# Embedding sum moved from the Vector engine into PSUM on TensorE, with paced gathers and part of one table fetched from the SP queue

A Trainium2 kernel in raw Bass, reviewed for correctness before it was run.

## The reference

~~~python
import numpy as np
import jax
import jax.numpy as jnp
def _softmax(x, axis=-1):
    return jax.nn.softmax(x, axis=axis)
def _gelu(x):
    return jax.nn.gelu(x, approximate=True)
def _silu(x):
    return jax.nn.silu(x)
def _sigmoid(x):
    return jax.nn.sigmoid(x)
def _layernorm(x, axis=-1, eps=1e-05):
    m = jnp.mean(x, axis=axis, keepdims=True)
    v = jnp.var(x, axis=axis, keepdims=True)
    return (x - m) / jnp.sqrt(v + eps)
def _scatter_add(tgt, idx, src, axis=0):
    return tgt.at[idx].add(src)
def _segment_sum(src, seg, n):
    return jax.ops.segment_sum(src, seg, n)
kernel_name = 'mk_rec_standalone_d1_rec_r8_31b990'
def setup_inputs(seed: int=0):
    np.random.seed(seed)
    _w = jnp.asarray
    def _rec_inputs():
        import jax
        import jax.numpy as jnp
        _rk = jax.random.key(seed)
        r_numerical = 8.7408e-05 + 1.0001 * jax.random.normal(jax.random.fold_in(_rk, 1), (512, 13), jnp.float32)
        r_cat_features = jnp.stack([jax.random.randint(jax.random.fold_in(jax.random.fold_in(_rk, 2), 0), (512,), 2, 6250, jnp.int32), jax.random.randint(jax.random.fold_in(jax.random.fold_in(_rk, 2), 1), (512,), 0, 49998, jnp.int32), jax.random.randint(jax.random.fold_in(jax.random.fold_in(_rk, 2), 2), (512,), 0, 49999, jnp.int32), jax.random.randint(jax.random.fold_in(jax.random.fold_in(_rk, 2), 3), (512,), 0, 6250, jnp.int32), jax.random.randint(jax.random.fold_in(jax.random.fold_in(_rk, 2), 4), (512,), 0, 49999, jnp.int32), jax.random.randint(jax.random.fold_in(jax.random.fold_in(_rk, 2), 5), (512,), 0, 6250, jnp.int32), jax.random.randint(jax.random.fold_in(jax.random.fold_in(_rk, 2), 6), (512,), 0, 6250, jnp.int32), jax.random.randint(jax.random.fold_in(jax.random.fold_in(_rk, 2), 7), (512,), 1, 49998, jnp.int32), jax.random.randint(jax.random.fold_in(jax.random.fold_in(_rk, 2), 8), (512,), 0, 49991, jnp.int32), jax.random.randint(jax.random.fold_in(jax.random.fold_in(_rk, 2), 9), (512,), 0, 49998, jnp.int32), jax.random.randint(jax.random.fold_in(jax.random.fold_in(_rk, 2), 10), (512,), 2, 49999, jnp.int32), jax.random.randint(jax.random.fold_in(jax.random.fold_in(_rk, 2), 11), (512,), 1, 49998, jnp.int32), jax.random.randint(jax.random.fold_in(jax.random.fold_in(_rk, 2), 12), (512,), 0, 6250, jnp.int32), jax.random.randint(jax.random.fold_in(jax.random.fold_in(_rk, 2), 13), (512,), 2, 49998, jnp.int32), jax.random.randint(jax.random.fold_in(jax.random.fold_in(_rk, 2), 14), (512,), 1, 6250, jnp.int32), jax.random.randint(jax.random.fold_in(jax.random.fold_in(_rk, 2), 15), (512,), 0, 49998, jnp.int32), jax.random.randint(jax.random.fold_in(jax.random.fold_in(_rk, 2), 16), (512,), 0, 6250, jnp.int32), jax.random.randint(jax.random.fold_in(jax.random.fold_in(_rk, 2), 17), (512,), 0, 49997, jnp.int32), jax.random.randint(jax.random.fold_in(jax.random.fold_in(_rk, 2), 18), (512,), 1, 6250, jnp.int32), jax.random.randint(jax.random.fold_in(jax.random.fold_in(_rk, 2), 19), (512,), 1, 49996, jnp.int32), jax.random.randint(jax.random.fold_in(jax.random.fold_in(_rk, 2), 20), (512,), 0, 6250, jnp.int32), jax.random.randint(jax.random.fold_in(jax.random.fold_in(_rk, 2), 21), (512,), 2, 49998, jnp.int32), jax.random.randint(jax.random.fold_in(jax.random.fold_in(_rk, 2), 22), (512,), 0, 6250, jnp.int32), jax.random.randint(jax.random.fold_in(jax.random.fold_in(_rk, 2), 23), (512,), 0, 6250, jnp.int32), jax.random.randint(jax.random.fold_in(jax.random.fold_in(_rk, 2), 24), (512,), 2, 6250, jnp.int32), jax.random.randint(jax.random.fold_in(jax.random.fold_in(_rk, 2), 25), (512,), 0, 49999, jnp.int32)], axis=0)
        return (r_numerical, r_cat_features)
    r_numerical, r_cat_features = _rec_inputs()
    def _L0_rec_setup():
        import jax, jax.numpy as jnp
        import numpy as np
        B, T, V, D, NN = (4096, 26, 6250, 128, 13)
        HID = [256, 128, 1]
        def _glorot(key, shape):
            fan_in, fan_out = (shape[0], shape[1])
            std = np.sqrt(2.0 / (fan_in + fan_out))
            return jax.random.normal(key, shape, jnp.float32) * std
        key = jax.random.key(seed)
        ks = jax.random.split(key, 12)
        inp = {}
        inp['numerical'] = jax.random.normal(ks[0], (B, NN), jnp.float32)
        inp['cat_features'] = jax.random.randint(ks[1], (T, B), 0, V, dtype=jnp.int32)
        inp['tables'] = jax.random.normal(ks[2], (T, V, D), jnp.float32) * 0.01
        inp['w_wide'] = _glorot(ks[3], (NN, 1))
        inp['b_wide'] = jax.random.normal(ks[4], (1,), jnp.float32) * np.sqrt(1.0)
        din = NN + T * D
        inp['W1'] = _glorot(ks[5], (din, HID[0]))
        inp['b1'] = jax.random.normal(ks[6], (HID[0],), jnp.float32) * np.sqrt(1.0 / HID[0])
        inp['W2'] = _glorot(ks[7], (HID[0], HID[1]))
        inp['b2'] = jax.random.normal(ks[8], (HID[1],), jnp.float32) * np.sqrt(1.0 / HID[1])
        inp['W3'] = _glorot(ks[9], (HID[1], HID[2]))
        inp['b3'] = jax.random.normal(ks[10], (HID[2],), jnp.float32) * np.sqrt(1.0 / HID[2])
        return inp
    _L0_rec_all = _L0_rec_setup()
    _L0_rec_in = {k: v for k, v in _L0_rec_all.items() if k in ('tables', 'w_wide', 'b_wide', 'W1', 'b1', 'W2', 'b2', 'W3', 'b3')}
    del _L0_rec_all
    return {'r_numerical': r_numerical, 'r_cat_features': r_cat_features, 'L0_rec_tables': _L0_rec_in['tables'], 'L0_rec_w_wide': _L0_rec_in['w_wide'], 'L0_rec_b_wide': _L0_rec_in['b_wide'], 'L0_rec_W1': _L0_rec_in['W1'], 'L0_rec_b1': _L0_rec_in['b1'], 'L0_rec_W2': _L0_rec_in['W2'], 'L0_rec_b2': _L0_rec_in['b2'], 'L0_rec_W3': _L0_rec_in['W3'], 'L0_rec_b3': _L0_rec_in['b3']}
def reference(r_numerical, r_cat_features, L0_rec_tables, L0_rec_w_wide, L0_rec_b_wide, L0_rec_W1, L0_rec_b1, L0_rec_W2, L0_rec_b2, L0_rec_W3, L0_rec_b3):
    import jax
    import jax.numpy as jnp
    def _L0_rec_ref(numerical, cat_features, tables, w_wide, b_wide, W1, b1, W2, b2, W3, b3):
        import jax, jax.numpy as jnp
        import numpy as np
        B, T, V, D, NN = (4096, 26, 6250, 128, 13)
        HID = [256, 128, 1]
        def _glorot(key, shape):
            fan_in, fan_out = (shape[0], shape[1])
            std = np.sqrt(2.0 / (fan_in + fan_out))
            return jax.random.normal(key, shape, jnp.float32) * std
        emb = jax.vmap(lambda tab, idx: tab[idx])(tables, cat_features)
        emb_btd = jnp.transpose(emb, (1, 0, 2))
        wide_num = jax.nn.relu(numerical @ w_wide + b_wide)
        cat_sum = jnp.sum(emb_btd, axis=1)
        linear_output = cat_sum + wide_num
        x = jnp.concatenate([numerical, emb_btd.reshape(numerical.shape[0], T * D)], axis=1)
        x = jax.nn.relu(x @ W1 + b1)
        x = jax.nn.relu(x @ W2 + b2)
        dnn_output = x @ W3 + b3
        return jax.nn.sigmoid(dnn_output + linear_output)
    y = _L0_rec_ref(r_numerical, r_cat_features, L0_rec_tables, L0_rec_w_wide, L0_rec_b_wide, L0_rec_W1, L0_rec_b1, L0_rec_W2, L0_rec_b2, L0_rec_W3, L0_rec_b3)
    return y
_drawn_inputs = setup_inputs
def setup_inputs(seed=0):
    import zlib
    import numpy as np
    out = dict(_drawn_inputs(seed))
    spreads = {}
    factors = {'L0_rec_b1': 3.356, 'L0_rec_b2': 3.5}
    for name, (base, spread) in spreads.items():
        noise = np.random.default_rng([zlib.crc32(name.encode()), seed]).standard_normal(out[name].shape)
        drawn = base * np.exp(spread * noise) if base else spread * noise
        out[name] = jnp.asarray(drawn.astype(out[name].dtype))
    for name, factor in factors.items():
        out[name] = (out[name] * factor).astype(out[name].dtype)
    return out
~~~

## The kernel before

This version passed the check below.

~~~python
from contextlib import ExitStack
import concourse.bass as bass
from concourse import mybir
F32 = mybir.dt.float32
I32 = mybir.dt.int32
ALU = mybir.AluOpType
ACT = mybir.ActivationFunctionType
P = 128
LATE = 2
SLOTS = 4
W1_CUTS = [0, 2, 8, 17, 26]
def build(nc, num, cat, tables, w_wide, b_wide, W1, b1, W2, b2, W3, b3, out):
    B, NUM = num.shape
    T, V, D = tables.shape
    H1, H2 = W2.shape
    CH = B // P
    KH = H1 // P
    K0 = NUM + 1
    BODY = T - LATE
    TILES = LATE * CH
    WHOLE = 16 * CH
    assert B == CH * P and D == P and H2 == P and KH == 2 and T * CH <= P and W1_CUTS[-1] == T
    rows = tables.rearrange("t v d -> (t v) d")
    ctx = ExitStack()
    with ctx:
        def sb(name, shape, dt=F32):
            return ctx.enter_context(nc.sbuf_tensor(name, shape, dt))
        def bank(name):
            return ctx.enter_context(nc.psum_tensor(name, [P, 512], F32))
        def sem(name):
            return ctx.enter_context(nc.semaphore(name))
        def chunk(c):
            return slice(c * P, (c + 1) * P)
        first_cat = sb("first_cat", [P, 1], I32)
        first_lim = sb("first_lim", [P, 1])
        first_neg = sb("first_neg", [P, 1])
        first_row = sb("first_row", [P, 1], I32)
        cat_sb = sb("cat_sb", [T * CH, P], I32)
        cat_lim = sb("cat_lim", [T * CH, P])
        cat_neg = sb("cat_neg", [T * CH, P])
        cat_row = sb("cat_row", [T * CH, P])
        base = sb("base", [P, T, CH], I32)
        row_idx = sb("row_idx", [P, T * CH], I32)
        ident = sb("ident", [P, P])
        w1 = sb("w1", [P, T, H1])
        w1_num = sb("w1_num", [NUM, H1])
        vec_rows = sb("vec_rows", [KH + 2, P])
        vec_cols = sb("vec_cols", [P, KH + 2])
        b1_col, b2_col, w3_col = vec_cols[:, 0:KH], vec_cols[:, KH:KH + 1], vec_cols[:, KH + 1:KH + 2]
        ones = sb("ones", [P, D])
        w3_wide = sb("w3_wide", [P, D])
        w_wide_sb = sb("w_wide_sb", [K0, 1])
        w2 = sb("w2", [P, KH, H2])
        b3_sb = sb("b3_sb", [P, 1])
        table_warm = sb("table_warm", [1, 1])
        num_sb = sb("num_sb", [P, CH, K0])
        num_t = sb("num_t", [K0, B])
        wide = sb("wide", [P, CH])
        emb = sb("emb", [P, T, CH, D])
        emb_t = sb("emb_t", [P, SLOTS, B])
        late_t = sb("late_t", [P, TILES, P])
        emb_sum = sb("emb_sum", [P, B])
        h1 = sb("h1", [P, KH, B])
        h2 = sb("h2", [H2, B])
        y = sb("y", [P, CH, D])
        first_layer = [bank(f"first_layer{k}") for k in range(KH)]
        turn = [bank(f"turn{i}") for i in range(2)]
        mlp = [bank(f"mlp{i}") for i in range(2)]
        final = [bank(f"final{i}") for i in range(2)]
        idx_bank, num_bank = mlp
        wide_bank, vec_bank = final
        first_loaded = sem("first_loaded")
        cat_loaded = sem("cat_loaded")
        num_loaded = sem("num_loaded")
        w1_num_loaded = sem("w1_num_loaded")
        small_loaded = sem("small_loaded")
        w1_loaded = [sem(f"w1_loaded{i}") for i in range(len(W1_CUTS) - 1)]
        ident_steps = sem("ident_steps")
        base_ready = sem("base_ready")
        ones_ready = sem("ones_ready")
        vecs_ready = sem("vecs_ready")
        w3_ready = sem("w3_ready")
        first_steps = sem("first_steps")
        cat_steps = sem("cat_steps")
        index_turned = sem("index_turned")
        rows_ready = sem("rows_ready")
        num_turned = sem("num_turned")
        num_copied = sem("num_copied")
        wide_done = sem("wide_done")
        vecs_turned = sem("vecs_turned")
        wide_ready = sem("wide_ready")
        gathered = [sem(f"gathered{t}") for t in range(BODY)]
        turned = sem("turned")
        copied = sem("copied")
        added = sem("added")
        used = sem("used")
        late_gathered = [sem(f"late_gathered{n}") for n in range(TILES)]
        late_turned = sem("late_turned")
        late_copied = sem("late_copied")
        h1_low_done = sem("h1_low_done")
        h1_high_done = sem("h1_high_done")
        h1_low_ready = sem("h1_low_ready")
        h1_high_ready = sem("h1_high_ready")
        h2_done = sem("h2_done")
        h2_ready = sem("h2_ready")
        final_done = sem("final_done")
        y_ready = sem("y_ready")
        stored = sem("stored")
        SMALL = 7
        block = ctx.enter_context(nc.Block())
        @block.sync
        def _(sp):
            with nc.allow_non_contiguous_dma(reason="one index for each partition"):
                sp.dma_start(first_cat[:, :], cat[0:1, 0:P].rearrange("a p -> p a")).then_inc(first_loaded, 16)
            for i, loaded in enumerate(w1_loaded):
                lo, hi = W1_CUTS[i], W1_CUTS[i + 1]
                sp.dma_start(w1[:, lo:hi, :], W1[NUM + lo * D:NUM + hi * D, :].rearrange("(t d) n -> d t n", d=D)
                             ).then_inc(loaded, 16)
            for c in range(CH):
                sp.wait_ge(y_ready, c + 1)
                sp.dma_start(out[chunk(c), :], y[:, c, :]).then_inc(stored, 16)
            sp.wait_ge(stored, 16 * CH)
        @block.gpsimd
        def _(gp):
            nc.gpsimd.memset(ident[:, :], 0.0).then_inc(ident_steps, 1)
            gp.wait_ge(ident_steps, 1)
            nc.gpsimd.affine_select(out=ident[:, :], in_=ident[:, :], compare_op=ALU.not_equal, fill=1.0,
                                    base=0, pattern=[[-1, P]], channel_multiplier=1).then_inc(ident_steps, 1)
            nc.gpsimd.iota(base[:, :, :], pattern=[[V, T], [0, CH]], base=0,
                           channel_multiplier=0).then_inc(base_ready, 1)
            def gather(t, c, index, landed):
                nc.gpsimd.indirect_dma_start(emb[:, t, c, :], None, rows, bass.IndirectOffsetOnAxis(ap=index, axis=0)
                                             ).then_inc(landed, 16)
            def column(t, c):
                return row_idx[:, t * CH + c:t * CH + c + 1]
            gp.wait_ge(first_steps, 3)
            gather(0, 0, first_row[:, :], gathered[0])
            gp.wait_ge(rows_ready, 1)
            for t in range(BODY):
                for c in range(CH):
                    if t + c > 0:
                        gather(t, c, column(t, c), gathered[t])
            for c in range(CH):
                for g in range(LATE):
                    gather(BODY + g, c, column(BODY + g, c), late_gathered[c * LATE + g])
        @block.tensor
        def _(pe):
            pe.wait_ge(ident_steps, 2)
            pe.wait_ge(cat_steps, 3)
            nc.tensor.transpose(idx_bank[:, 0:T * CH], cat_row[:, :],
                                ident[0:T * CH, 0:T * CH]).then_inc(index_turned, 1)
            pe.wait_ge(num_loaded, 16)
            pe.wait_ge(ones_ready, 1)
            for c in range(CH):
                mm = nc.tensor.transpose(num_bank[0:K0, chunk(c)], num_sb[:, c, :], ident[:, :])
            mm.then_inc(num_turned, 1)
            pe.wait_ge(num_copied, 1)
            pe.wait_ge(w1_num_loaded, 16)
            for k in range(KH):
                nc.tensor.matmul(first_layer[k][:, :], w1_num[:, chunk(k)], num_t[0:NUM, :], start=True, stop=True)
            pe.wait_ge(small_loaded, 16 * SMALL)
            for c in range(CH):
                mm = nc.tensor.matmul(wide_bank[:, c:c + 1], num_t[:, chunk(c)], w_wide_sb[:, :],
                                      start=True, stop=True)
            mm.then_inc(wide_done, 1)
            nc.tensor.transpose(vec_bank[:, 0:KH + 2], vec_rows[:, :],
                                ident[0:KH + 2, 0:KH + 2]).then_inc(vecs_turned, 1)
            def turn_table(t):
                pe.wait_ge(gathered[t], WHOLE)
                if t >= 2:
                    pe.wait_ge(added, t - 1)
                for c in range(CH):
                    mm = nc.tensor.transpose(turn[t % 2][:, chunk(c)], emb[:, t, c, :], ident[:, :])
                mm.then_inc(turned, 1)
            def sum_table(t):
                if t in W1_CUTS:
                    pe.wait_ge(w1_loaded[W1_CUTS.index(t)], 16)
                pe.wait_ge(copied, t + 1)
                for k in range(KH):
                    mm = nc.tensor.matmul(first_layer[k][:, :], w1[:, t, chunk(k)], emb_t[:, t % SLOTS, :],
                                          start=False, stop=False, skip_group_check=True)
                mm.then_inc(used, 1)
            turn_table(0)
            for t in range(1, BODY):
                turn_table(t)
                sum_table(t - 1)
            def turn_tile(n):
                c, g = divmod(n, LATE)
                pe.wait_ge(late_gathered[n], 16)
                if n < 2:
                    pe.wait_ge(added, BODY - 1 + n)
                else:
                    pe.wait_ge(late_copied, n - 1)
                nc.tensor.transpose(turn[n % 2][:, 0:P], emb[:, BODY + g, c, :], ident[:, :]
                                    ).then_inc(late_turned, 1)
            def add_tile(n):
                c, g = divmod(n, LATE)
                nc.tensor.matmul(final[c % 2][:, 0:D], ident[:, :], emb[:, BODY + g, c, :],
                                 start=False, stop=False, skip_group_check=True)
            def sum_tile(n):
                c, g = divmod(n, LATE)
                pe.wait_ge(late_copied, n + 1)
                for k, (done, ready) in enumerate([(h1_low_done, h1_low_ready), (h1_high_done, h1_high_ready)]):
                    if c >= 1 and g == 0:
                        pe.wait_ge(ready, c)
                    mm = nc.tensor.matmul(first_layer[k][:, chunk(c)], w1[:, BODY + g, chunk(k)], late_t[:, n, :],
                                          start=False, stop=False, skip_group_check=True)
                    if g == LATE - 1:
                        mm.then_inc(done, 1)
            def add_body(c):
                if c == 0:
                    pe.wait_ge(added, BODY)
                    pe.wait_ge(wide_ready, 1)
                    pe.wait_ge(vecs_ready, 1)
                if c >= 2:
                    pe.wait_ge(y_ready, c - 1)
                nc.tensor.matmul(final[c % 2][:, 0:D], emb_sum[:, chunk(c)], ident[:, :],
                                 start=True, stop=False, skip_group_check=True)
            def layer2(c):
                for k, ready in enumerate([h1_low_ready, h1_high_ready]):
                    pe.wait_ge(ready, c + 1)
                    mm = nc.tensor.matmul(mlp[c % 2][:, 0:P], w2[:, k, :], h1[:, k, chunk(c)],
                                          start=(k == 0), stop=(k == KH - 1))
                mm.then_inc(h2_done, 1)
            def layer3(c):
                pe.wait_ge(h2_ready, c + 1)
                if c == 0:
                    pe.wait_ge(w3_ready, 1)
                nc.tensor.matmul(final[c % 2][:, 0:D], h2[:, chunk(c)], w3_wide[:, :],
                                 start=False, stop=True, skip_group_check=True).then_inc(final_done, 1)
            turn_tile(0)
            sum_table(BODY - 1)
            for c in range(CH):
                n = c * LATE
                if c >= 1:
                    turn_tile(n)
                    layer2(c - 1)
                add_body(c)
                add_tile(n)
                sum_tile(n)
                turn_tile(n + 1)
                if c >= 1:
                    layer3(c - 1)
                add_tile(n + 1)
                sum_tile(n + 1)
            layer2(CH - 1)
            layer3(CH - 1)
        @block.vector
        def _(dve):
            nc.vector.memset(num_sb[:, :, NUM:K0], 1.0).then_inc(ones_ready, 1)
            nc.vector.memset(ones[:, :], 1.0).then_inc(ones_ready, 1)
            dve.wait_ge(first_loaded, 16)
            nc.vector.tensor_scalar(first_lim[:, :], first_cat[:, :], float(-V), float(V - 1), ALU.max, ALU.min
                                    ).then_inc(first_steps, 1)
            dve.wait_ge(cat_loaded, 16)
            nc.vector.tensor_scalar(cat_lim[:, :], cat_sb[:, :], float(-V), float(V - 1), ALU.max, ALU.min
                                    ).then_inc(cat_steps, 1)
            dve.wait_ge(first_steps, 1)
            nc.vector.tensor_scalar(first_neg[:, :], first_lim[:, :], 0.0, float(V), ALU.is_lt, ALU.mult
                                    ).then_inc(first_steps, 1)
            dve.wait_ge(cat_steps, 1)
            nc.vector.tensor_scalar(cat_neg[:, :], cat_lim[:, :], 0.0, float(V), ALU.is_lt, ALU.mult
                                    ).then_inc(cat_steps, 1)
            dve.wait_ge(first_steps, 2)
            nc.vector.tensor_tensor(first_row[:, :], first_neg[:, :], first_lim[:, :], ALU.add
                                    ).then_inc(first_steps, 1)
            dve.wait_ge(cat_steps, 2)
            nc.vector.tensor_tensor(cat_row[:, :], cat_neg[:, :], cat_lim[:, :], ALU.add).then_inc(cat_steps, 1)
            dve.wait_ge(base_ready, 1)
            dve.wait_ge(index_turned, 1)
            nc.vector.tensor_tensor(row_idx[:, :], idx_bank[:, 0:T * CH], base[:, :, :].rearrange("p t c -> p (t c)"),
                                    ALU.add).then_inc(rows_ready, 1)
            dve.wait_ge(num_turned, 1)
            nc.vector.tensor_copy(num_t[:, :], num_bank[0:K0, :]).then_inc(num_copied, 1)
            dve.wait_ge(wide_done, 1)
            dve.wait_ge(small_loaded, 16 * SMALL)
            nc.vector.tensor_scalar(wide[:, :], wide_bank[:, 0:CH], 0.0, b3_sb[:, 0:1], ALU.max, ALU.add
                                    ).then_inc(wide_ready, 1)
            dve.wait_ge(vecs_turned, 1)
            nc.vector.tensor_copy(vec_cols[:, :], vec_bank[:, 0:KH + 2]).then_inc(vecs_ready, 1)
            dve.wait_ge(vecs_ready, 1)
            dve.wait_ge(ones_ready, 2)
            nc.vector.tensor_scalar(w3_wide[:, :], ones[:, :], w3_col, None, ALU.mult).then_inc(w3_ready, 1)
            for t in range(BODY):
                dve.wait_ge(copied, t + 1)
                if t == 0:
                    nc.vector.tensor_copy(emb_sum[:, :], turn[0][:, :]).then_inc(added, 1)
                else:
                    dve.wait_ge(added, t)
                    nc.vector.tensor_tensor(emb_sum[:, :], turn[t % 2][:, :], emb_sum[:, :], ALU.add
                                            ).then_inc(added, 1)
            def relu_h1_high(c):
                dve.wait_ge(h1_high_done, c + 1)
                nc.vector.tensor_scalar(h1[:, 1, chunk(c)], first_layer[1][:, chunk(c)], b1_col[:, 1:2], 0.0,
                                        ALU.add, ALU.max).then_inc(h1_high_ready, 1)
            def relu_h2(c):
                dve.wait_ge(h2_done, c + 1)
                nc.vector.tensor_scalar(h2[:, chunk(c)], mlp[c % 2][:, 0:P], b2_col, 0.0, ALU.add, ALU.max
                                        ).then_inc(h2_ready, 1)
            for c in range(CH):
                relu_h1_high(c)
                relu_h2(c)
        @block.scalar
        def _(act):
            act.dma_start(cat_sb[:, :], cat.rearrange("t (c p) -> (t c) p", p=P)).then_inc(cat_loaded, 16)
            act.wait_ge(ones_ready, 1)
            act.dma_start(num_sb[:, :, 0:NUM], num.rearrange("(c p) k -> p c k", p=P)).then_inc(num_loaded, 16)
            act.dma_start(w1_num[:, :], W1[0:NUM, :]).then_inc(w1_num_loaded, 16)
            act.dma_start(w_wide_sb[0:NUM, :], w_wide).then_inc(small_loaded, 16)
            act.dma_start(w_wide_sb[NUM:K0, :], b_wide.unsqueeze(0)).then_inc(small_loaded, 16)
            act.dma_start(b3_sb[:, :], b3.partition_broadcast(P)).then_inc(small_loaded, 16)
            act.dma_start(vec_rows[0:KH, :], b1.rearrange("(k p) -> k p", p=P)).then_inc(small_loaded, 16)
            act.dma_start(vec_rows[KH:KH + 1, :], b2.unsqueeze(0)).then_inc(small_loaded, 16)
            act.dma_start(vec_rows[KH + 1:KH + 2, :], W3.rearrange("p a -> a p")).then_inc(small_loaded, 16)
            act.dma_start(w2[:, :, :], W2.rearrange("(k p) n -> p k n", p=P)).then_inc(small_loaded, 16)
            act.wait_ge(ident_steps, 2)
            nc.scalar.activation(table_warm[:, :], ident[0:1, 0:1], ACT.Sigmoid)
            for t in range(BODY):
                act.wait_ge(turned, t + 1)
                if t >= SLOTS:
                    act.wait_ge(used, t - SLOTS + 1)
                nc.scalar.copy(emb_t[:, t % SLOTS, :], turn[t % 2][:, :]).then_inc(copied, 1)
            def copy_tile(n):
                act.wait_ge(late_turned, n + 1)
                nc.scalar.copy(late_t[:, n, :], turn[n % 2][:, 0:P]).then_inc(late_copied, 1)
            def relu_h1_low(c):
                act.wait_ge(h1_low_done, c + 1)
                nc.scalar.activation(h1[:, 0, chunk(c)], first_layer[0][:, chunk(c)], ACT.Relu,
                                     bias=b1_col[:, 0:1]).then_inc(h1_low_ready, 1)
            def squash(c):
                act.wait_ge(final_done, c + 1)
                nc.scalar.activation(y[:, c, :], final[c % 2][:, 0:D], ACT.Sigmoid,
                                     bias=wide[:, c:c + 1]).then_inc(y_ready, 1)
            act.wait_ge(vecs_ready, 1)
            act.wait_ge(wide_ready, 1)
            for c in range(CH):
                copy_tile(c * LATE)
                copy_tile(c * LATE + 1)
                relu_h1_low(c)
                if c >= 1:
                    squash(c - 1)
            squash(CH - 1)
_NAMES = ["r_numerical", "r_cat_features", "L0_rec_tables", "L0_rec_w_wide", "L0_rec_b_wide", "L0_rec_W1",
          "L0_rec_b1", "L0_rec_W2", "L0_rec_b2", "L0_rec_W3", "L0_rec_b3"]
def kernel(**inputs):
    import numpy as np
    import concourse.bacc as bacc
    from concourse import mybir
    from concourse.bass_utils import run_bass_kernel_spmd
    nc = bacc.Bacc("TRN2", target_bir_lowering=False, num_devices=1)
    arrays, args = {}, []
    for name in _NAMES:
        a = np.ascontiguousarray(inputs[name])
        arrays[f"in_{name}"] = a
        args.append(nc.dram_tensor(f"in_{name}", a.shape, mybir.dt.from_np(a.dtype), kind="ExternalInput").ap())
    shape = (inputs["r_numerical"].shape[0], inputs["L0_rec_tables"].shape[2])
    args.append(nc.dram_tensor("out", shape, mybir.dt.float32, kind="ExternalOutput").ap())
    build(nc, *args)
    result = run_bass_kernel_spmd(nc, [arrays], core_ids=[0])
    return result.results[0]["out"]
~~~

## The change

The change takes the running embedding sum off the Vector engine: an identity matmul per table accumulates it in one PSUM bank, `total`, which the late tiles, layer 3 and the sigmoid then share. Two 128-row tiles of table 0 leave the Pool gather queue and are fetched row by row from SP, using byte offsets loaded into registers, so table 0 moves late in `ORDER`. The Pool gathers are paced so that only a few are in flight. The small `wide` and bias-column results move into a spare bank, `misc`, and the ACT tail runs `squash(c - 1)` before `relu_h1_low(c)`.

~~~diff
--- before.py
+++ after.py
@@ -2,13 +2,17 @@
 import concourse.bass as bass
 from concourse import mybir
 F32 = mybir.dt.float32
 I32 = mybir.dt.int32
+U8 = mybir.dt.uint8
 ALU = mybir.AluOpType
 ACT = mybir.ActivationFunctionType
 P = 128
 LATE = 2
 SLOTS = 4
+AHEAD = 5
+BY_SYNC = [(0, 2), (0, 3)]
+REGS = 32
 W1_CUTS = [0, 2, 8, 17, 26]
 def build(nc, num, cat, tables, w_wide, b_wide, W1, b1, W2, b2, W3, b3, out):
     B, NUM = num.shape
     T, V, D = tables.shape
@@ -17,11 +21,17 @@
     KH = H1 // P
     K0 = NUM + 1
     BODY = T - LATE
     TILES = LATE * CH
-    WHOLE = 16 * CH
+    ROW = D * 4
     assert B == CH * P and D == P and H2 == P and KH == 2 and T * CH <= P and W1_CUTS[-1] == T
+    ORDER = [*range(1, BODY - 3), 0, *range(BODY - 3, BODY)]
+    assert len(ORDER) == BODY and all(t == 0 for t, c in BY_SYNC)
+    BODY_TILES = [(0, 0)] + [(t, c) for t in ORDER for c in range(CH) if (t, c) != (0, 0) and (t, c) not in BY_SYNC]
+    def by_pool(t):
+        return sum((t, c) not in BY_SYNC for c in range(CH))
     rows = tables.rearrange("t v d -> (t v) d")
+    row_bytes = tables.bitcast(U8).rearrange("t v d -> t (v d)")
     ctx = ExitStack()
     with ctx:
         def sb(name, shape, dt=F32):
             return ctx.enter_context(nc.sbuf_tensor(name, shape, dt))
@@ -38,8 +48,9 @@
         cat_sb = sb("cat_sb", [T * CH, P], I32)
         cat_lim = sb("cat_lim", [T * CH, P])
         cat_neg = sb("cat_neg", [T * CH, P])
         cat_row = sb("cat_row", [T * CH, P])
+        cat_byte = sb("cat_byte", [T * CH, P], I32)
         base = sb("base", [P, T, CH], I32)
         row_idx = sb("row_idx", [P, T * CH], I32)
         ident = sb("ident", [P, P])
         w1 = sb("w1", [P, T, H1])
@@ -58,18 +69,17 @@
         wide = sb("wide", [P, CH])
         emb = sb("emb", [P, T, CH, D])
         emb_t = sb("emb_t", [P, SLOTS, B])
         late_t = sb("late_t", [P, TILES, P])
-        emb_sum = sb("emb_sum", [P, B])
         h1 = sb("h1", [P, KH, B])
         h2 = sb("h2", [H2, B])
         y = sb("y", [P, CH, D])
         first_layer = [bank(f"first_layer{k}") for k in range(KH)]
         turn = [bank(f"turn{i}") for i in range(2)]
         mlp = [bank(f"mlp{i}") for i in range(2)]
-        final = [bank(f"final{i}") for i in range(2)]
+        total, misc = bank("total"), bank("misc")
         idx_bank, num_bank = mlp
-        wide_bank, vec_bank = final
+        wide_cols, vec_place = misc[:, 0:CH], misc[:, CH:CH + KH + 2]
         first_loaded = sem("first_loaded")
         cat_loaded = sem("cat_loaded")
         num_loaded = sem("num_loaded")
         w1_num_loaded = sem("w1_num_loaded")
@@ -83,17 +93,18 @@
         first_steps = sem("first_steps")
         cat_steps = sem("cat_steps")
         index_turned = sem("index_turned")
         rows_ready = sem("rows_ready")
+        bytes_ready = sem("bytes_ready")
+        fetched = {tile: sem(f"fetched{tile[0]}_{tile[1]}") for tile in BY_SYNC}
         num_turned = sem("num_turned")
         num_copied = sem("num_copied")
         wide_done = sem("wide_done")
         vecs_turned = sem("vecs_turned")
         wide_ready = sem("wide_ready")
-        gathered = [sem(f"gathered{t}") for t in range(BODY)]
+        gathered = {t: sem(f"gathered{t}") for t in ORDER}
         turned = sem("turned")
         copied = sem("copied")
-        added = sem("added")
         used = sem("used")
         late_gathered = [sem(f"late_gathered{n}") for n in range(TILES)]
         late_turned = sem("late_turned")
         late_copied = sem("late_copied")
@@ -115,8 +126,18 @@
             for i, loaded in enumerate(w1_loaded):
                 lo, hi = W1_CUTS[i], W1_CUTS[i + 1]
                 sp.dma_start(w1[:, lo:hi, :], W1[NUM + lo * D:NUM + hi * D, :].rearrange("(t d) n -> d t n", d=D)
                              ).then_inc(loaded, 16)
+            sp.wait_ge(bytes_ready, 1)
+            for t, c in BY_SYNC:
+                for lo in range(0, P, REGS):
+                    regs = [sp.alloc_register(f"at{c}_{lo + i}") for i in range(REGS)]
+                    sp.load(regs, cat_byte[t * CH + c:t * CH + c + 1, lo:lo + REGS])
+                    for i in range(REGS):
+                        at = sp.snap(regs[i], donate=True, min_val=0, max_val=(V - 1) * ROW)
+                        sp.dma_start(emb[lo + i:lo + i + 1, t, c, :].bitcast(U8), row_bytes[t:t + 1, bass.ds(at, ROW)]
+                                     ).then_inc(fetched[t, c], 16)
+                    del at, regs
             for c in range(CH):
                 sp.wait_ge(y_ready, c + 1)
                 sp.dma_start(out[chunk(c), :], y[:, c, :]).then_inc(stored, 16)
             sp.wait_ge(stored, 16 * CH)
@@ -135,15 +156,25 @@
                 return row_idx[:, t * CH + c:t * CH + c + 1]
             gp.wait_ge(first_steps, 3)
             gather(0, 0, first_row[:, :], gathered[0])
             gp.wait_ge(rows_ready, 1)
-            for t in range(BODY):
-                for c in range(CH):
-                    if t + c > 0:
-                        gather(t, c, column(t, c), gathered[t])
-            for c in range(CH):
-                for g in range(LATE):
-                    gather(BODY + g, c, column(BODY + g, c), late_gathered[c * LATE + g])
+            landed = 0
+            last_tile = {t: max(k for k, tile in enumerate(BODY_TILES) if tile[0] == t) for t in ORDER if t != 0}
+            ends = sorted((k, t) for t, k in last_tile.items())
+            def pace(k, landed):
+                while landed < len(ends) and ends[landed][0] <= k - AHEAD:
+                    landed += 1
+                    if landed == len(ends) or ends[landed][0] > k - AHEAD:
+                        t = ends[landed - 1][1]
+                        gp.wait_ge(gathered[t], 16 * by_pool(t))
+                return landed
+            for k, (t, c) in enumerate(BODY_TILES[1:], start=1):
+                landed = pace(k, landed)
+                gather(t, c, column(t, c), gathered[t])
+            for n in range(TILES):
+                c, g = divmod(n, LATE)
+                landed = pace(len(BODY_TILES) + n, landed)
+                gather(BODY + g, c, column(BODY + g, c), late_gathered[n])
         @block.tensor
         def _(pe):
             pe.wait_ge(ident_steps, 2)
             pe.wait_ge(cat_steps, 3)
@@ -159,64 +190,62 @@
             for k in range(KH):
                 nc.tensor.matmul(first_layer[k][:, :], w1_num[:, chunk(k)], num_t[0:NUM, :], start=True, stop=True)
             pe.wait_ge(small_loaded, 16 * SMALL)
             for c in range(CH):
-                mm = nc.tensor.matmul(wide_bank[:, c:c + 1], num_t[:, chunk(c)], w_wide_sb[:, :],
+                mm = nc.tensor.matmul(wide_cols[:, c:c + 1], num_t[:, chunk(c)], w_wide_sb[:, :],
                                       start=True, stop=True)
             mm.then_inc(wide_done, 1)
-            nc.tensor.transpose(vec_bank[:, 0:KH + 2], vec_rows[:, :],
+            nc.tensor.transpose(vec_place, vec_rows[:, :],
                                 ident[0:KH + 2, 0:KH + 2]).then_inc(vecs_turned, 1)
-            def turn_table(t):
-                pe.wait_ge(gathered[t], WHOLE)
-                if t >= 2:
-                    pe.wait_ge(added, t - 1)
+            def turn_table(step):
+                t = ORDER[step]
+                pe.wait_ge(gathered[t], 16 * by_pool(t))
+                if step >= 2:
+                    pe.wait_ge(copied, step - 1)
                 for c in range(CH):
-                    mm = nc.tensor.transpose(turn[t % 2][:, chunk(c)], emb[:, t, c, :], ident[:, :])
+                    if (t, c) in BY_SYNC:
+                        pe.wait_ge(fetched[t, c], 16 * P)
+                    mm = nc.tensor.transpose(turn[step % 2][:, chunk(c)], emb[:, t, c, :], ident[:, :])
                 mm.then_inc(turned, 1)
-            def sum_table(t):
-                if t in W1_CUTS:
-                    pe.wait_ge(w1_loaded[W1_CUTS.index(t)], 16)
-                pe.wait_ge(copied, t + 1)
+            def wait_w1(t, seen=set()):
+                part = max(i for i, lo in enumerate(W1_CUTS) if lo <= t)
+                if part not in seen:
+                    pe.wait_ge(w1_loaded[part], 16)
+                    seen.add(part)
+            def sum_table(step):
+                t = ORDER[step]
+                nc.tensor.matmul(total[:, :], ident[:, :], emb[:, t, :, :], start=(step == 0), stop=False,
+                                 skip_group_check=True)
+                wait_w1(t)
+                pe.wait_ge(copied, step + 1)
                 for k in range(KH):
-                    mm = nc.tensor.matmul(first_layer[k][:, :], w1[:, t, chunk(k)], emb_t[:, t % SLOTS, :],
+                    mm = nc.tensor.matmul(first_layer[k][:, :], w1[:, t, chunk(k)], emb_t[:, step % SLOTS, :],
                                           start=False, stop=False, skip_group_check=True)
                 mm.then_inc(used, 1)
-            turn_table(0)
-            for t in range(1, BODY):
-                turn_table(t)
-                sum_table(t - 1)
+            for step in range(BODY):
+                turn_table(step)
+                sum_table(step)
             def turn_tile(n):
                 c, g = divmod(n, LATE)
                 pe.wait_ge(late_gathered[n], 16)
                 if n < 2:
-                    pe.wait_ge(added, BODY - 1 + n)
+                    pe.wait_ge(copied, BODY - 1 + n)
                 else:
                     pe.wait_ge(late_copied, n - 1)
                 nc.tensor.transpose(turn[n % 2][:, 0:P], emb[:, BODY + g, c, :], ident[:, :]
                                     ).then_inc(late_turned, 1)
-            def add_tile(n):
-                c, g = divmod(n, LATE)
-                nc.tensor.matmul(final[c % 2][:, 0:D], ident[:, :], emb[:, BODY + g, c, :],
-                                 start=False, stop=False, skip_group_check=True)
             def sum_tile(n):
                 c, g = divmod(n, LATE)
+                nc.tensor.matmul(total[:, chunk(c)], ident[:, :], emb[:, BODY + g, c, :],
+                                 start=False, stop=False, skip_group_check=True)
                 pe.wait_ge(late_copied, n + 1)
                 for k, (done, ready) in enumerate([(h1_low_done, h1_low_ready), (h1_high_done, h1_high_ready)]):
                     if c >= 1 and g == 0:
                         pe.wait_ge(ready, c)
                     mm = nc.tensor.matmul(first_layer[k][:, chunk(c)], w1[:, BODY + g, chunk(k)], late_t[:, n, :],
                                           start=False, stop=False, skip_group_check=True)
                     if g == LATE - 1:
                         mm.then_inc(done, 1)
-            def add_body(c):
-                if c == 0:
-                    pe.wait_ge(added, BODY)
-                    pe.wait_ge(wide_ready, 1)
-                    pe.wait_ge(vecs_ready, 1)
-                if c >= 2:
-                    pe.wait_ge(y_ready, c - 1)
-                nc.tensor.matmul(final[c % 2][:, 0:D], emb_sum[:, chunk(c)], ident[:, :],
-                                 start=True, stop=False, skip_group_check=True)
             def layer2(c):
                 for k, ready in enumerate([h1_low_ready, h1_high_ready]):
                     pe.wait_ge(ready, c + 1)
                     mm = nc.tensor.matmul(mlp[c % 2][:, 0:P], w2[:, k, :], h1[:, k, chunk(c)],
@@ -225,24 +254,19 @@
             def layer3(c):
                 pe.wait_ge(h2_ready, c + 1)
                 if c == 0:
                     pe.wait_ge(w3_ready, 1)
-                nc.tensor.matmul(final[c % 2][:, 0:D], h2[:, chunk(c)], w3_wide[:, :],
+                nc.tensor.matmul(total[:, chunk(c)], h2[:, chunk(c)], w3_wide[:, :],
                                  start=False, stop=True, skip_group_check=True).then_inc(final_done, 1)
-            turn_tile(0)
-            sum_table(BODY - 1)
             for c in range(CH):
                 n = c * LATE
+                turn_tile(n)
                 if c >= 1:
-                    turn_tile(n)
                     layer2(c - 1)
-                add_body(c)
-                add_tile(n)
                 sum_tile(n)
                 turn_tile(n + 1)
                 if c >= 1:
                     layer3(c - 1)
-                add_tile(n + 1)
                 sum_tile(n + 1)
             layer2(CH - 1)
             layer3(CH - 1)
         @block.vector
@@ -269,27 +293,20 @@
             dve.wait_ge(base_ready, 1)
             dve.wait_ge(index_turned, 1)
             nc.vector.tensor_tensor(row_idx[:, :], idx_bank[:, 0:T * CH], base[:, :, :].rearrange("p t c -> p (t c)"),
                                     ALU.add).then_inc(rows_ready, 1)
+            nc.vector.tensor_scalar(cat_byte[:, :], cat_row[:, :], float(ROW), None, ALU.mult).then_inc(bytes_ready, 1)
             dve.wait_ge(num_turned, 1)
             nc.vector.tensor_copy(num_t[:, :], num_bank[0:K0, :]).then_inc(num_copied, 1)
             dve.wait_ge(wide_done, 1)
             dve.wait_ge(small_loaded, 16 * SMALL)
-            nc.vector.tensor_scalar(wide[:, :], wide_bank[:, 0:CH], 0.0, b3_sb[:, 0:1], ALU.max, ALU.add
+            nc.vector.tensor_scalar(wide[:, :], wide_cols, 0.0, b3_sb[:, 0:1], ALU.max, ALU.add
                                     ).then_inc(wide_ready, 1)
             dve.wait_ge(vecs_turned, 1)
-            nc.vector.tensor_copy(vec_cols[:, :], vec_bank[:, 0:KH + 2]).then_inc(vecs_ready, 1)
+            nc.vector.tensor_copy(vec_cols[:, :], vec_place).then_inc(vecs_ready, 1)
             dve.wait_ge(vecs_ready, 1)
             dve.wait_ge(ones_ready, 2)
             nc.vector.tensor_scalar(w3_wide[:, :], ones[:, :], w3_col, None, ALU.mult).then_inc(w3_ready, 1)
-            for t in range(BODY):
-                dve.wait_ge(copied, t + 1)
-                if t == 0:
-                    nc.vector.tensor_copy(emb_sum[:, :], turn[0][:, :]).then_inc(added, 1)
-                else:
-                    dve.wait_ge(added, t)
-                    nc.vector.tensor_tensor(emb_sum[:, :], turn[t % 2][:, :], emb_sum[:, :], ALU.add
-                                            ).then_inc(added, 1)
             def relu_h1_high(c):
                 dve.wait_ge(h1_high_done, c + 1)
                 nc.vector.tensor_scalar(h1[:, 1, chunk(c)], first_layer[1][:, chunk(c)], b1_col[:, 1:2], 0.0,
                                         ALU.add, ALU.max).then_inc(h1_high_ready, 1)
@@ -314,13 +331,13 @@
             act.dma_start(vec_rows[KH + 1:KH + 2, :], W3.rearrange("p a -> a p")).then_inc(small_loaded, 16)
             act.dma_start(w2[:, :, :], W2.rearrange("(k p) n -> p k n", p=P)).then_inc(small_loaded, 16)
             act.wait_ge(ident_steps, 2)
             nc.scalar.activation(table_warm[:, :], ident[0:1, 0:1], ACT.Sigmoid)
-            for t in range(BODY):
-                act.wait_ge(turned, t + 1)
-                if t >= SLOTS:
-                    act.wait_ge(used, t - SLOTS + 1)
-                nc.scalar.copy(emb_t[:, t % SLOTS, :], turn[t % 2][:, :]).then_inc(copied, 1)
+            for step in range(BODY):
+                act.wait_ge(turned, step + 1)
+                if step >= SLOTS:
+                    act.wait_ge(used, step - SLOTS + 1)
+                nc.scalar.copy(emb_t[:, step % SLOTS, :], turn[step % 2][:, :]).then_inc(copied, 1)
             def copy_tile(n):
                 act.wait_ge(late_turned, n + 1)
                 nc.scalar.copy(late_t[:, n, :], turn[n % 2][:, 0:P]).then_inc(late_copied, 1)
             def relu_h1_low(c):
@@ -328,18 +345,18 @@
                 nc.scalar.activation(h1[:, 0, chunk(c)], first_layer[0][:, chunk(c)], ACT.Relu,
                                      bias=b1_col[:, 0:1]).then_inc(h1_low_ready, 1)
             def squash(c):
                 act.wait_ge(final_done, c + 1)
-                nc.scalar.activation(y[:, c, :], final[c % 2][:, 0:D], ACT.Sigmoid,
+                nc.scalar.activation(y[:, c, :], total[:, chunk(c)], ACT.Sigmoid,
                                      bias=wide[:, c:c + 1]).then_inc(y_ready, 1)
             act.wait_ge(vecs_ready, 1)
             act.wait_ge(wide_ready, 1)
             for c in range(CH):
                 copy_tile(c * LATE)
                 copy_tile(c * LATE + 1)
-                relu_h1_low(c)
                 if c >= 1:
                     squash(c - 1)
+                relu_h1_low(c)
             squash(CH - 1)
 _NAMES = ["r_numerical", "r_cat_features", "L0_rec_tables", "L0_rec_w_wide", "L0_rec_b_wide", "L0_rec_W1",
           "L0_rec_b1", "L0_rec_W2", "L0_rec_b2", "L0_rec_W3", "L0_rec_b3"]
 def kernel(**inputs):
~~~

## The check

The check is the build for the chip, then a run in the instruction-level simulator with its race detector on. The run must end, and the outputs must be finite and agree with the reference within bounds. The ways it can end:

A. it passes
B. a data race: two accesses to the same memory (SBUF, PSUM or DRAM) that nothing orders, a PSUM bank conflict among them
C. a semaphore race: a wait that different increments can meet, or an increment or clear that is not ordered with a wait and can change what the wait sees
D. deadlock or hang: instructions wait on each other for ever, whether the build finds the cycle, the simulator stops, or the run times out
E. NaN or inf turns up in an output or on the way
F. wrong values: finite, but they differ from the reference by more than the check allows
G. a read of memory that was never written or still holds another tile's data, or an access out of bounds
H. the build refuses the kernel: no space, an operand or instruction that the hardware rules do not allow, or a check of the builder such as low-precision accumulation
I. the chip stops the program with an error

## The review, before the run

The sizes are CH=4, BODY=24, TILES=8, ROW=512. PSUM holds `first_layer` x2, `turn` x2, `mlp` x2, `total` and `misc`, which makes eight banks, so space is not a problem.

**PSUM bank sharing (most doubtful).** The old kernel kept two engines off one bank everywhere. `final` alternated, `wide_bank` and `vec_bank` were separate, and `first_layer` still has `pe.wait_ge(ready, c)` although its chunks are disjoint. The PSUM page of the Trainium skill says that two engines in one bank and 32-partition quadrant collide even at disjoint columns. Two places now lack this order.

- `total`: in trip c≥1 PE runs `layer3(c - 1)`, which raises `final_done` to c. It then runs `sum_tile(n + 1)`, whose first instruction writes `total[:, chunk(c)]`. ACT's `squash(c - 1)` waits only for `final_done` and reads `total[:, chunk(c - 1)]`. The `late_copied` wait comes after that matmul, and PE no longer waits for `y_ready`.
  - Trip c=1 as example: `squash(0)` reads columns 0–127 while PE may write columns 128–255, on all four quadrants.
  - Moving `squash` earlier protects only the next trip. `layer2(c)` waits for `h1_low_ready` c+1, which follows `squash(c - 1)` on ACT.
- `misc`: PE writes `wide_cols`, increments `wide_done`, and at once transposes into `vec_place`. DVE reads `wide_cols` after `wide_done` and waits for `vecs_turned` only afterwards. The transpose and the read are unordered in one bank.

Bytes are disjoint in both places, so a purely byte-level detector would stay silent. One that knows banks would report them.

**Accumulation flags.** `start=(step == 0)` is the only clear in `total`; every later writer has `start=False`. The clears in `misc` drop bits, not data. Safe.

**Semaphore counts.**
- `gathered[0]` gets 2 x 16 = 32 and the wait is `16 * by_pool(0)` = 32. Other tables get 64 against 64.
- `fetched` gets 128 x 16 = 2048 per tile, waited at `16 * P`. Only the full total is waited for, so partial completions cannot satisfy it.
- `pace`: ends are 4, 8, …, 80, 85, 89, 93. At k=9 it waits for table 1, issued at k=1–4. At k=98 it waits for table 23, issued at k=90–93. It never waits for an unissued gather.

**Buffer reuse.** `turn[step % 2]` is rewritten after `copied` ≥ step-1, which is the copy of step-2. Late tiles 0 and 1 wait for `copied` 23 and 24, and later ones for `late_copied`. `emb_t` keeps its `used` wait. Safe.

**Deadlock.** `squash(0)` needs `layer3(0)`, which needs `turn_tile(3)`, `late_copied` 2 and `h2_ready` 1. None depends on `relu_h1_low(1)`. SP waits for `bytes_ready` before its stores, and that needs only setup work. No cycle.

**W1 parts.** `wait_w1` meets parts 0, 1, 2, 3 at t=1, 2, 8, 17. Late tables 24 and 25 fall in part 3. Safe.

**Indices and numerics.** The largest byte offset is 6249 x 512 = 3,199,488, below 2^24, so the multiply is exact. The offset plus 512 ends at 3,200,000, the table's length. `cat_byte` rows 2 and 3 belong to table 0, chunks 2 and 3, with no base to add. `cat_row` is ordered before its new reader through `index_turned`.

**Layout.** `total[p, c*128+d]` sums `emb[p, t, c, d]`; `layer3` adds batch rows on the same partitions, and the bias is `wide[:, c]`. Correct. SP writes each `emb` row once and PE waits for it. No uninitialised reads.

**Build.** Thirty-two live SP registers, the byte bitcasts and the 3-D moving operand `emb[:, t, :, :]` are new. None looks illegal, but register pressure is not shown by the code.

The least trusted place is the `total` write at the head of `sum_tile(n + 1)` beside `squash(c - 1)`, with `misc` close behind.

A 0.27, B 0.60, C 0.02, D 0.02, E 0.01, F 0.01, G 0.01, H 0.05, I 0.01

Forecast: B

## The result

The version failed with a data race.

~~~text
PsumBankConflict: PSUM bank conflict (core 0): DVE READ(misc) and the earlier PE WRITE(misc) both use PSUM bank 7, partitions 0-31, and nothing orders them: the earlier instruction is PE instruction #12 and engine DVE is only synchronized with PE instructions through #11. Two engines may not access one 2048-byte PSUM bank within the same 32-partition quadrant at the same time, reads included and whether or not their bytes overlap (here partitions 0-127 on PE and 0-127 on DVE): the bank is one single-ported RAM per partition and the hardware does not arbitrate. On trn2 the NEFF runs to completion and NRT reports TRAINIUM_NC_ERROR_TYPE_PSUM_COLLISION (NRT_EXEC_COMPLETED_WITH_ERR, code 1004), a colliding read can return corrupted data and a colliding Activation or DVE write is mostly dropped; measured for every pairing of a PE write, an Activation read or write and a DVE read or write in one block, clean across quadrants and across banks. Order the two with a semaphore wait, or put them on different banks. (neuron-cc's scheduler fences such pairs, in a pass concourse does not run; Tile serializes the accesses to each PSUM bank.)
Prior Instruction I-690 :  PE Matmult out=[dt.float32@misc_set+4:[[512, 128], [1, 4]]] in=[dt.float32@ident_set:[[128, 4], [1, 4]], dt.float32@vec_rows_set:[[128, 4], [1, 128]]] start_tensor_calc=True stop_tensor_calc=True is_transpose=True tile_size=(32, 128) tile_position=(0, 0)  update:S[vecs_turned]++1
Current Instruction I-1046 : DVE TensorScalarPtr wait:S[small_loaded]>=112 out=[dt.float32@wide_set:[[4, 128], [1, 4]]] in=[dt.float32@misc_set:[[512, 128], [1, 4]], 0, dt.float32@b3_sb_set:[[1, 128], [1, 1]]] op0=AluOpType.max reverse0=False op1=AluOpType.add reverse1=False apply_transpose=False is_tensor_scalar_addr=False is_scalar_tensor_tensor=False is_tensor_tensor_scan=False negate_second_output=False  update:S[wide_ready]++1
~~~

## The repair

A later version passed the same check. Against the failing version:

~~~diff
--- before.py
+++ after.py
@@ -41,6 +41,8 @@
             return ctx.enter_context(nc.semaphore(name))
         def chunk(c):
             return slice(c * P, (c + 1) * P)
+        def total_of(c):
+            return total[c % 2][:, chunk(c // 2)]
         first_cat = sb("first_cat", [P, 1], I32)
         first_lim = sb("first_lim", [P, 1])
         first_neg = sb("first_neg", [P, 1])
@@ -76,9 +78,9 @@
         first_layer = [bank(f"first_layer{k}") for k in range(KH)]
         turn = [bank(f"turn{i}") for i in range(2)]
         mlp = [bank(f"mlp{i}") for i in range(2)]
-        total, misc = bank("total"), bank("misc")
+        total = [bank(f"total{i}") for i in range(2)]
         idx_bank, num_bank = mlp
-        wide_cols, vec_place = misc[:, 0:CH], misc[:, CH:CH + KH + 2]
+        wide_cols, vec_place = mlp[0][:, 0:CH], mlp[1][:, 0:KH + 2]
         first_loaded = sem("first_loaded")
         cat_loaded = sem("cat_loaded")
         num_loaded = sem("num_loaded")
@@ -213,8 +215,9 @@
                     seen.add(part)
             def sum_table(step):
                 t = ORDER[step]
-                nc.tensor.matmul(total[:, :], ident[:, :], emb[:, t, :, :], start=(step == 0), stop=False,
-                                 skip_group_check=True)
+                for i in range(2):
+                    nc.tensor.matmul(total[i][:, 0:B // 2], ident[:, :], emb[:, t, i:CH:2, :],
+                                     start=(step == 0), stop=False, skip_group_check=True)
                 wait_w1(t)
                 pe.wait_ge(copied, step + 1)
                 for k in range(KH):
@@ -235,7 +238,9 @@
                                     ).then_inc(late_turned, 1)
             def sum_tile(n):
                 c, g = divmod(n, LATE)
-                nc.tensor.matmul(total[:, chunk(c)], ident[:, :], emb[:, BODY + g, c, :],
+                if c >= 2 and g == 0:
+                    pe.wait_ge(y_ready, c - 1)
+                nc.tensor.matmul(total_of(c), ident[:, :], emb[:, BODY + g, c, :],
                                  start=False, stop=False, skip_group_check=True)
                 pe.wait_ge(late_copied, n + 1)
                 for k, (done, ready) in enumerate([(h1_low_done, h1_low_ready), (h1_high_done, h1_high_ready)]):
@@ -255,7 +260,7 @@
                 pe.wait_ge(h2_ready, c + 1)
                 if c == 0:
                     pe.wait_ge(w3_ready, 1)
-                nc.tensor.matmul(total[:, chunk(c)], h2[:, chunk(c)], w3_wide[:, :],
+                nc.tensor.matmul(total_of(c), h2[:, chunk(c)], w3_wide[:, :],
                                  start=False, stop=True, skip_group_check=True).then_inc(final_done, 1)
             for c in range(CH):
                 n = c * LATE
@@ -346,7 +351,7 @@
                                      bias=b1_col[:, 0:1]).then_inc(h1_low_ready, 1)
             def squash(c):
                 act.wait_ge(final_done, c + 1)
-                nc.scalar.activation(y[:, c, :], total[:, chunk(c)], ACT.Sigmoid,
+                nc.scalar.activation(y[:, c, :], total_of(c), ACT.Sigmoid,
                                      bias=wide[:, c:c + 1]).then_inc(y_ready, 1)
             act.wait_ge(vecs_ready, 1)
             act.wait_ge(wide_ready, 1)
~~~

## Which parts matter

Each of these was run through the same check:

- only the part of the repair at lines 44 to 44 (from `first_cat = sb("first_cat", [P, 1], I32)`) of the failing version: failed with a data race, as before
- only the part of the repair at lines 216 to 217 (from `nc.tensor.matmul(total[:, :], ident[:, :], emb[:, t, :, :], start=(ste`) of the failing version: was refused by the build ("IndexError: too many indices for AP: access pattern is 1-dimensional, but 2 were indexed /   line 376, in kernel: build(nc, *args) /   line 177, in build: @block.tensor")
- the repair without its part at lines 79 to 81 (from `total, misc = bank("total"), bank("misc")`) of the failing version: was refused by the build ("IndexError: too many indices for AP: access pattern is 1-dimensional, but 2 were indexed /   line 380, in kernel: build(nc, *args) /   line 179, in build: @block.tensor")

## Why

**The fault.** The change puts two small PE results into one new bank:

`total, misc = bank("total"), bank("misc")`
`wide_cols, vec_place = misc[:, 0:CH], misc[:, CH:CH + KH + 2]`

In the passing kernel these results were `wide_bank` and `vec_bank`, the two separate banks of `final`. Their waits were enough there. The change keeps the waits and merges the banks.

**The order of events.** Count PE's matmuls and transposes from one.
- The index transpose is #1.
- The four `num_bank` transposes are #2 to #5.
- The two `first_layer` matmuls are #6 and #7.
- The four `wide_cols` matmuls are #8 to #11, and the last of them carries `mm.then_inc(wide_done, 1)`.
- The transpose into `vec_place` is #12. PE issues it with no wait in between.

DVE waits for `wide_done` and `small_loaded`, then runs `nc.vector.tensor_scalar(wide[:, :], wide_cols, 0.0, b3_sb[:, 0:1], ALU.max, ALU.add`. Its `dve.wait_ge(vecs_turned, 1)` comes only after that read.

So at the read DVE knows of PE only through #11, which is what the message says. Write #12 covers columns 4 to 7 of `misc` and the read covers columns 0 to 3. The bytes are disjoint, but both are in bank 7 on all four quadrants.

**What the repair does.** The line `wide_cols, vec_place = mlp[0][:, 0:CH], mlp[1][:, 0:KH + 2]` separates the pair again, so transpose #12 and the DVE read use different banks. By reading, this cures the reported pair, because the two no longer share a bank. By reading, the reuse of `mlp` is ordered at both ends:
- PE waits for `num_copied` before these writes, and DVE signals it after reading both `idx_bank` and `num_bank`.
- The first matmul of `layer2(0)` waits for `h1_low_ready`. ACT raises it after `act.wait_ge(vecs_ready, 1)` and `act.wait_ge(wide_ready, 1)`, which DVE's two reads of the small results raise.

**The rest of the repair concerns `total`.** It was not what the tool reported, since the run stopped at `misc`. By reading, `total` has the same flaw.
- In trip c≥1, `layer3(c - 1)` raises `final_done`.
- `sum_tile(n + 1)` then writes another chunk of the same bank.
- `squash(c - 1)` on ACT reads that bank after waiting only for `final_done`.

That conflict was not run on its own. The repair makes `total` two banks chosen by `c % 2` and adds `pe.wait_ge(y_ready, c - 1)` for c≥2. The helper `total_of` and the split of the table sum by `emb[:, t, i:CH:2, :]` only follow that layout.

**What the partial runs decide.**
- The helper alone failed as before, so it cures nothing by itself.
- The split sum alone, and the repair without its bank lines, were refused by the build. They index a single bank as if it were a list.
- No run separates the `misc` cure from the `total` cure.

A smaller repair for the reported pair would be to move `dve.wait_ge(vecs_turned, 1)` above the `tensor_scalar` that reads `wide_cols` (not run). It would leave the `total` pair unordered. Whether the check would then report `total` is not settled by any run.

## On a chip

Yes, if the two accesses overlap in time: the PSUM page of the Trainium skill says the hardware does not arbitrate, raises `PSUM_COLLISION` (status 1004) and mostly gives a colliding reader wrong data, even at disjoint columns. A corrupted entry of `wide` would then enter the sigmoid of its batch row as the bias. How often the overlap would occur in this kernel is not shown.

## The review in hindsight

The forecast was right and the reported pair was named. The deciding step was: "PE writes `wide_cols`, increments `wide_done`, and at once transposes into `vec_place`. DVE reads `wide_cols` after `wide_done` and waits for `vecs_turned` only afterwards." It treated the bank as the unit to be ordered, not the bytes, and compared the merged banks with the separate ones of the old kernel.

One flaw is the ranking. The review put `total` first and `misc` "close behind". The `misc` pair lies in the setup, before any table is summed, and needs no loop trip to see, so it was the likelier first report. The `total` suspicion is supported by the code and the repair treats it, but no run confirmed it alone.

## What to carry to other kernels

When a change merges PSUM results into fewer banks, check again every wait that was enough while they were apart: two engines must be ordered per bank and 32-partition quadrant, even at disjoint columns. For each reader, find the last producer instruction its wait covers, then look at what the producer issues next into the same bank. A semaphore raised by one result says nothing of a neighbouring result written right after it.
